# A change to a kernel

A Trainium2 kernel in raw Bass. Each change is traced through the code before it is run; then its result is given, and at the end why.

## The inputs

From the reference program:

~~~python
kernel_name = 'mk_adaln_d1_jaxref_r8_a32c88'
~~~

The reference program's inputs, by name, type and shape:

~~~text
L0_attn_hidden_states: float32 [4, 512, 512]
L0_attn_Wq: float32 [4096, 512]
L0_attn_Wkr: float32 [512, 512]
L0_attn_Wdk: float32 [512, 512]
L0_attn_Wupk: float32 [512, 512]
L0_attn_Wupv: float32 [1024, 512]
L0_attn_Wo: float32 [512, 4096]
L0_ffn_router_weight: float32 [64, 512]
L0_ffn_router_bias: float32 [64]
L0_ffn_expert_bias: float32 [64, 512]
L0_c: float32 [4, 512]
L0_wmod: float32 [512, 3072]
~~~

## The kernel

This version passes the check below. Parts that the changes do not touch are left out, as marked.

~~~python
from contextlib import ExitStack
import numpy as np
import concourse.bass as bass
from concourse import mybir
F32 = mybir.dt.float32
F32R = mybir.dt.float32r
ALU = mybir.AluOpType
ACT = mybir.ActivationFunctionType
P = 128
BATCH, SEQ, HID = 4, 512, 512
HEADS, KV, HD = 32, 8, 128
GROUP = HEADS // KV
LOW = 64
ROPE_HALF = 32
EXPERTS = 64
CH = HID // P
QT = SEQ // P
TILES = BATCH * QT
UNITS = KV * BATCH
ALL = UNITS * GROUP
SHARED = BATCH - 1
# ... lines 22 to 24 left out
KVC = NOPE + HD
CAUSAL = P * QT * (QT + 1) // 2
# ... lines 27 to 29 left out
LOWEST = -3e38
# ... lines 31 to 33 left out
FIRST_CHUNKS = CHUNKS[4:]
FIRST = len(FIRST_CHUNKS)
SUB = 32
SUBS = P // SUB
# ... lines 38 to 40 left out
EARLY_TILES = SHARED * QT
# ... lines 42 to 51 left out
def passes(a, b):
    return [(a[0], b[1]), (a[1], b[0]), (a[0], b[0])]
# ... lines 54 to 73 left out
def build(nc, A, out):
    ctx = ExitStack()
    with ctx:
        F_RING, W_RING = 5, 4
        base = (nc.sbuf_base + 63) // 64 * 64
        class Region:
            def __init__(self, start):
                self.at = start
            def take(self, name, shape, dt=F32):
                t = nc.alloc_sbuf_tensor_at(name, shape, dt, offset=self.at)
                self.at += (4 * int(np.prod(shape[1:])) + 31) // 32 * 32
                return t
        whole = Region(base)
        ident = whole.take("ident", [P, P])
        cos_t = whole.take("cos_t", [P, SEQ])
        cos_k = whole.take("cos_k", [P, SEQ])
        sin_t = whole.take("sin_t", [P, SEQ])
        mask = whole.take("mask", [P, SEQ])
        y = whole.take("y", [P, TILES, HID])
        modT = whole.take("modT", [P, 2, CH, BATCH])
        stage = [whole.take(f"stage{i}", [P, HID]) for i in range(2)]
        hi_start = whole.at
        lo_start = hi_start + 4 * BATCH * CH * SEQ
# ... lines 97 to 121 stand in the diff
        probs = whole.take("probs", [P, CAUSAL])
        probs_end = whole.at
        qT1_at = whole.at + 2 * 4 * SEQ
        qT = [[whole.take(f"qT_{p}{i}", [P, SEQ], F32R) for p in ("hi", "lo")] for i in range(2)]
        kT = [whole.take(f"kT_{p}", [P, SEQ], F32R) for p in ("hi", "lo")]
        v = [[whole.take(f"v_{p}{i}", [P, QT, HD], F32R) for p in ("hi", "lo")] for i in range(2)]
        v_end = whole.at
        v1_at = v_end - 2 * 4 * SEQ
        kv_raw = whole.take("kv_raw", [P, SEQ])
        wait_slot = whole.take("wait_slot", [P, QT])
        kv_rot = whole.take("kv_rot", [P, SEQ])
        rot_c = whole.take("rot_c", [P, SEQ])
        rot_s = whole.take("rot_s", [P, SEQ])
        row_min, row_sum, row_inv = (
            [whole.take(f"{n}{i}", [P, QT]) for i in range(2)] for n in ("row_min", "row_sum", "row_inv"))
        router_bias = whole.take("router_bias", [P, EXPERTS])
# ... lines 138 to 141 left out
        modT_end = whole.take("modT_end", [P, 2, CH])
        assert whole.at <= nc.sbuf_usable_end
        hT_bytes = 4 * CH * SEQ
        after0 = Region(lo_start)
        experts = after0.take("experts", [EXPERTS, HID])
        router = after0.take("router", [P, CH, EXPERTS])
        logit, rest, weight = ([after0.take(f"{n}{i}", [P, EXPERTS]) for i in range(W_RING)]
                               for n in ("logit", "rest", "weight"))
        weightT = [after0.take(f"weightT{i}", [EXPERTS, P]) for i in range(W_RING)]
        assert after0.at <= lo_start + hT_bytes
        after1 = Region(lo_start + hT_bytes)
        after2 = Region(lo_start + 2 * hT_bytes)
        h2 = [(after1 if i < F_RING - 1 else after2).take(f"h2_{i}", [P, HID]) for i in range(F_RING)]
        gate1, shift2, scale2, gate2 = [], [], [], []
        for b in range(SHARED):
            under = Region(hi_start + b * hT_bytes)
            for tiles, n in ((gate1, "gate1"), (shift2, "shift2"), (scale2, "scale2"), (gate2, "gate2")):
                tiles.append(under.take(f"{n}_{b}", [P, HID]))
# ... lines 160 to 166 stand in the diff
        wup_lo = [early.take("wup_lo0", [P, CH, 2 * KVC], F32R)]
        wup_in.append(Region(early.at).take("wup_in1", [P, CH, 2 * KVC]))
        wup_lo.append(early.take("wup_lo1", [P, CH, 2 * KVC], F32R))
        wc_out = [early.take(f"wc_out{i}", [P, 2 * KVC]) for i in range(4)]
        wdk_hi = early.take("wdk_hi", [P, CH, HID], F32R)
        wdk_in = Region(early.at).take("wdk_in", [P, CH, HID])
        wdk = [wdk_hi, early.take("wdk_lo", [P, CH, HID], F32R)]
        assert early.at <= probs_at
        modrow = Region(probs_at).take("modrow", [BATCH, 2, HID])
        under_v1 = Region(v1_at)
        h_raw = [under_v1.take(f"h_raw{i}", [P, SEQ]) for i in range(2)]
        assert under_v1.at <= v_end
# ... lines 179 to 191 left out
        for j, at in enumerate((hi_start + 2 * hT_bytes, lo_start + 2 * hT_bytes,
                                hi_start + 3 * hT_bytes, lo_start + 3 * hT_bytes)):
            wmod.append(Region(at).take(f"wmod{j}", [P, CH, HID]))
        wmod += wmod[0:2]
        bank = {n: ctx.enter_context(nc.psum_tensor(f"bank_{n}", [P, 512], F32))
# ... lines 197 to 201 left out
        vblocks_d = [nc.dram_tensor(f"vblocks{i}", [P, SEQ], F32).ap() for i in range(2)]
        v_raw = kv_raw[:].rearrange("p (i k a) -> p k i a", i=SUBS, a=SUB)
        v_parts = [[w[:].rearrange("p k (i a) -> p k i a", a=SUB) for w in ws] for ws in v]
        blocks_d = [nc.dram_tensor(f"blocks{i}", [P, CAUSAL], F32).ap() for i in range(2)]
        mod_d = nc.dram_tensor("mod_scratch", [4, BATCH, HID], F32).ap()
# ... lines 207 to 210 left out
        wmod_v = A["wmod"].rearrange("(c p) (j n) -> j p c n", p=P, n=HID)
        LAST_UNIT = UNITS - 1
        def q_bank(t):
            return bank["pv" if t < 3 else "s3"]
        def kv_bank(u):
            return bank["o3" if u == 0 else "s2"]
        def pv_bank(t):
# ... lines 218 to 223 stand in the diff
            return probs[:, q_offset(qt):q_offset(qt + 1)]
        def moved(t):
            return t < BY_PE
        def queries(ap, t):
            return ap.rearrange("p (i q a) -> p i q a", i=SUBS, a=SUB) if moved(t) else ap
        def queries_in_order(ap, t):
            return ap.rearrange("p (q i a) -> p i q a", i=SUBS, a=SUB) if moved(t) else ap
# ... lines 231 to 239 left out
        def sem(name):
            return ctx.enter_context(nc.semaphore(name))
# ... lines 242 to 250 left out
        d_tw = [sem(f"d_tw{i}") for i in range(2)]
# ... lines 252 to 254 left out
        d_xin, d_xend, d_router = sem("d_xin"), sem("d_xend"), sem("d_router")
        d_modT = sem("d_modT")
        d_rows = [sem(f"d_rows{b}") for b in range(BATCH)]
        d_out = [sem(f"d_out{i}") for i in range(F_RING)]
# ... lines 259 to 266 left out
        pe_s, pe_qp, pe_pv = sem("pe_s"), sem("pe_qp"), sem("pe_pv")
        act_t, act_exp, act_norm, act_q, act_o = (sem("act_t"), sem("act_exp"), sem("act_norm"), sem("act_q"),
# ... lines 269 to 275 left out
        dve_vt, dve_v, dve_kr, dve_y = sem("dve_vt"), sem("dve_v"), sem("dve_kr"), sem("dve_y")
# ... lines 277 to 311 left out
        def tensor_program(pe):
            def modulation(j):
# ... lines 314 to 318 left out
                for c in range(CH):
                    mm = pe.matmul(ps[0:BATCH, :], c_silu[:, c, :], wmod[j][:, c, :], start=(c == 0), stop=(c == CH - 1))
                mm.then_inc(pe_mod, 1)
            def transpose_modulation():
                pe.wait_ge(dve_mod, MOD_DONE[1])
                pe.wait_ge(d_ident, 16)
                for j in range(2):
                    for c in range(CH):
                        o = (j * CH + c) * BATCH
                        mm = pe.transpose(bank["pv"][:, o:o + BATCH], modrow[:, j, c * P:(c + 1) * P],
                                          ident[0:BATCH, 0:BATCH])
                mm.then_inc(pe_modT, 1)
            def transpose_h(n):
# ... lines 332 to 336 left out
                for j in range(QT):
                    mm = pe.transpose(ps[:, j * P:(j + 1) * P], y[:, QT * b + j, c * P:(c + 1) * P], ident[:])
                mm.then_inc(pe_xt, 1)
            def combine(i):
# ... lines 341 to 346 left out
                for m in range(CH):
                    for k, (down, up) in enumerate(passes(wdk, (wup_hi, wup_lo[n % 2]))):
                        mm = pe.matmul(ps[:, 0:2 * KVC], down[:, m, c * P:(c + 1) * P], up[:, m, :],
# ... lines 350 to 358 left out
            def q_proj(t):
# ... lines 360 to 365 left out
                for c in range(CH):
                    for n, (w, x) in enumerate(passes(wq, hT)):
                        mm = pe.matmul(q_bank(t)[:], w[:, h, c, :], x[:, b * CH + c, :],
                                       start=(c == 0 and n == 0), stop=(c == CH - 1 and n == 2))
                mm.then_inc(pe_qp, 1)
            def k_proj(u):
# ... lines 372 to 375 left out
                for c in range(CH):
                    for n, (w, x) in enumerate(passes(wk, hT)):
                        mm = pe.matmul(kv_bank(u)[:], w[:, c, :], x[:, b * CH + c, :],
                                       start=(c == 0 and n == 0), stop=(c == CH - 1 and n == 2))
                mm.then_inc(pe_k, 1)
            def v_proj(u):
                pe.wait_ge(dve_kr, u + 1)
                if u > 0:
                    pe.wait_ge(dve_s, score_read(GROUP * (u - 1) + 3, 2))
                wait_weights(u, "wv")
                b = place(u)[1]
                for c in range(CH):
                    for n, (w, x) in enumerate(passes(wv, hT)):
                        mm = pe.matmul(kv_bank(u)[:], w[:, c, :], x[:, b * CH + c, :],
                                       start=(c == 0 and n == 0), stop=(c == CH - 1 and n == 2))
                mm.then_inc(pe_v, 1)
            def scores(t, tiles, before=None):
                if tiles[0] == QUERY_ORDER[0]:
                    pe.wait_ge(pool_q, t + 1)
                    if t % GROUP == 0:
                        pe.wait_ge(pool_k, t // GROUP + 1)
                    if t > 0:
                        pe.wait_ge(dve_s, score_read(t - 1, 0))
                    if t >= 2:
                        pe.wait_ge(dve_r, min(t + 2, ALL))
                u, h = t // GROUP, t % GROUP
                for qt in tiles:
# ... lines 403 to 406 left out
                    if qt == 2 and before is not None:
                        tile_waits((wT_copy, before - 3), last=EARLY_TILES - 1)
                    if qt == 1 and before is not None:
                        tile_waits((h2T_copy, before - 1), last=EARLY_TILES - 1)
                    for n, (q, k) in enumerate(passes(qT[t % 2], kT)):
                        mm = pe.matmul(score_bank[qt], q[:, qt * P:(qt + 1) * P], k[:, 0:(qt + 1) * P],
                                       start=(n == 0), stop=(n == 2))
                    mm.then_inc(pe_s, 1)
            def transpose_part(t, n):
# ... lines 416 to 419 left out
                for kb in keys:
                    for qt in reversed(range(kb, QT)):
# ... lines 422 to 424 left out
                        mm = pe.transpose(bank[name][:, o:o + P], row(t, qt)[:, kb * P:(kb + 1) * P], ident[:])
                mm.then_inc(pe_t, 1)
            def values(t):
                u, h = t // GROUP, t % GROUP
                if moved(t):
                    pe.wait_ge(pool_t, 2 * t + 2)
                else:
                    pe.wait_ge(dve_e, len(T_PARTS))
                if h == 0:
                    pe.wait_ge(dve_v, u + 1)
                if t > 0 and moved(t):
# ... lines 436 to 442 stand in the diff
                        else:
                            to, ps = pv_bank(t)[:, kb * P:SEQ], p[:, at:at + size]
                        mm = pe.matmul(to, a[:, kb, :], ps,
                                       start=(kb == 0 and n == 0), stop=(kb == KEY_ORDER[-1] and n == 2))
                mm.then_inc(pe_pv, 1)
            def out_head(t, tiles=range(QT)):
                u, h = t // GROUP, t % GROUP
                last = ALL - 2 if u == LAST_UNIT else GROUP * u + GROUP - 1
# ... lines 451 to 454 left out
                for j in tiles:
                    if h == 0 and u > 0:
                        pe.wait_ge(dve_y, QT * (u - 1) + j + 2)
                    for n, (o, w) in enumerate(passes(heads_out(t), wo)):
                        mm = pe.matmul(bank[f"o{j}"][:], o[:, j * P:(j + 1) * P], w[:, h, :],
                                       start=(h == 0 and n == 0), stop=(t == last and n == 2))
                    if t == last:
                        mm.then_inc(pe_op, 1)
            def ffn_transpose(i, ps):
# ... lines 464 to 484 stand in the diff
                    pe.matmul(bank[ps][:], weightT[i % W_RING][:], experts[:], start=True, stop=True).then_inc(
                        mix_done, 1)
            def tile_waits(*pairs, last=TILES - 1):
                for s, i in pairs:
                    if i >= 0:
                        pe.wait_ge(s, min(i, last) + 1)
            def step(t):
                u, h, n, before = t // GROUP, t % GROUP, ffn_tile(t), ffn_tile(t - 1)
# ... lines 493 to 495 left out
                if t + 3 < ALL:
                    q_proj(t + 3)
                if h == 0 and u + 1 < UNITS:
                    k_proj(u + 1)
                if h == 2 and u + 1 < UNITS:
                    v_proj(u + 1)
                if t >= 2:
                    out_head(t - 2)
                if n is not None:
# ... lines 505 to 511 stand in the diff
                    ffn_transpose(early(n - 1), "s1")
                    tile_waits((bias, n - 2), last=EARLY_TILES - 1)
                    ffn_weights_T(early(n - 3), "s2")
            modulation(0)
            modulation(1)
# ... lines 517 to 561 left out
            pe.wait_ge(dve_mod, MOD_READ[5])
            combine(15)
            transpose_h(15)
            pe.wait_ge(act_comb, COMBINED)
            pe.wait_ge(pool_h, BATCH * CH)
            for t in range(BY_PE):
# ... lines 568 to 573 stand in the diff
                for t in (ALL - 3, ALL - 1, ALL - 2):
# ... lines 575 to 605 stand in the diff
                act.wait_ge(d_wdk, 16)
                for m in range(CH):
                    act.activation(wdk[0][:, m, :], wdk_in[:, m, :], ACT.Copy).then_inc(split_w, 1)
            def split_up(n):
                act.wait_ge(d_wup[n % 2], 16 * (n // 2 + 1))
                if n > 0:
                    act.wait_ge(pe_comb, CH * n)
                act.activation(wup_hi[:], wup_in[n % 2][:], ACT.Copy).then_inc(split_w, 1)
            def combine(i):
# ... lines 615 to 617 left out
                act.activation(wc_out[i % 4][:], bank[COMBINE_BANKS[i]][:, 0:2 * KVC], ACT.Copy).then_inc(act_comb, 1)
            def split_h(n):
# ... lines 620 to 623 left out
                act.activation(hT[0][:, n, :], h_raw[n % 2][:], ACT.Copy).then_inc(act_h, 1)
# ... lines 625 to 627 left out
            def split_first(i):
                hi, _ = chunk_target(FIRST_CHUNKS[i])
                act.wait_ge(d_w[i % 2], first_landed(i))
                act.activation(hi, stage[i % 2][:], ACT.Copy).then_inc(act_w, 1)
            def split_chunk(g, i):
                name = CHUNKS[i]
                hi, _ = chunk_target(name)
# ... lines 635 to 639 left out
                else:
                    counted, past = reader(name)
                    act.wait_ge(counted, past(SHARED * (g + 1) - 1))
                    act.wait_ge(d_ws[name], 32 * (g + 1))
                act.activation(hi, stage[i % 2][:], ACT.Copy).then_inc(act_w, 1)
            def q_split(t):
# ... lines 646 to 648 left out
                act.activation(qT[t % 2][0][:], rot_c[:], ACT.Copy).then_inc(act_q, 1)
            def k_split(u):
                act.wait_ge(pool_ka, u + 1)
                if u > 0:
                    act.wait_ge(pe_s, 4 * GROUP * u)
                act.activation(kT[0][:], kv_raw[:], ACT.Copy).then_inc(act_k, 1)
            def v_split_hi(u):
                act.wait_ge(d_vr[u % 2], 16 * SUBS * (u // 2 + 1))
                if u > 1:
                    act.wait_ge(pe_pv, GROUP * (u - 1))
                act.activation(v_parts[u % 2][0], v_raw, ACT.Copy).then_inc(act_v, 1)
            def exponentials(t, half):
                m = t % 2
                for qt in HALVES[half]:
                    act.wait_ge(dve_s, score_read(t, qt))
                    ins = act.activation(row(t, qt), row(t, qt), ACT.Exp, bias=row_min[m][:, qt:qt + 1], scale=-1.0,
                                         accum_out=row_sum[m][:, qt:qt + 1])
                ins.then_inc(act_exp, 1)
            def normalise(t, half):
                act.wait_ge(dve_ri, 2 * t + half + 1)
                for qt in HALVES[half]:
                    ins = act.activation(row(t, qt), row(t, qt), ACT.Copy, scale=row_inv[t % 2][:, qt:qt + 1])
                ins.then_inc(act_norm, 1)
            def split_part_hi(n):
                at, size = part_range(n)
                act.wait_ge(pe_t, n + 1)
# ... lines 675 to 685 stand in the diff
                               ACT.Copy).then_inc(act_o, 1)
            def ffn_h2T(i, ps):
                if 0 <= i < TILES:
# ... lines 689 to 707 stand in the diff
                if 0 <= i < TILES:
                    s, w = small[i % F_RING], i % W_RING
# ... lines 710 to 726 stand in the diff
                if n is not None:
                    ffn_exp(early(n - 3))
                exponentials(t + 1, 0)
# ... lines 730 to 735 stand in the diff
                    q_split(t + 3)
                for g, i in pieces(t):
                    split_chunk(g, i)
                if n is not None:
                    ffn_h2T(early(n - 1), "s1")
                    ffn_weights_copy(early(n - 3), "s2")
            act.dma_start(c_in[:], A["c"]).then_inc(d_c, 16)
            act.dma_start(ident[:], A["ident"]).then_inc(d_ident, 16)
            act.wait_ge(d_c, 16)
            act.activation(c_exp[:], c_in[:], ACT.Exp, scale=-1.0).then_inc(act_pro, 1)
# ... lines 746 to 796 left out
            combine(15)
            split_h(15)
            q_split(2)
            act.wait_ge(pe_comb, COMBINED)
            for s in d_wc:
# ... lines 802 to 830 stand in the diff
                dve.wait_ge(pe_mod, j + 1)
                where = modrow[:, j % 2, :]
                if j in (2, 3):
                    dve.wait_ge(pe_modT, 1)
                if j >= 4:
# ... lines 836 to 838 left out
                elif j in (1, 4):
                    dve.tensor_scalar(where, ps[0:BATCH, :], 1.0, None, ALU.add).then_inc(dve_mod, 1)
                else:
                    if j == 5:
                        dve.wait_ge(dve_mod, MOD_DONE[2])
                    dve.tensor_scalar(gate_a[:], ps[0:BATCH, :], 0.0, 2.0, ALU.is_ge, ALU.mult).then_inc(dve_mod, 1)
                    dve.wait_ge(dve_mod, MOD_READ[j] - 1)
                    dve.scalar_tensor_tensor(out=gate_b[:], in0=gate_a[:], scalar=-1.0, in1=ps[0:BATCH, :],
                                             op0=ALU.add, op1=ALU.mult).then_inc(dve_mod, 1)
# ... lines 848 to 850 left out
                    dve.scalar_tensor_tensor(out=where, in0=gate_a[:], scalar=-1.0, in1=gate_b[:],
                                             op0=ALU.add, op1=ALU.mult).then_inc(dve_mod, 1)
            def transpose_modulation():
                dve.wait_ge(pe_modT, 1)
                dve.tensor_copy(modT[:].rearrange("p j c b -> p (j c b)"),
                                bank["pv"][:, 0:2 * CH * BATCH]).then_inc(dve_pro, 1)
# ... lines 857 to 872 left out
            def modulate_h(n):
# ... lines 874 to 880 left out
                dve.tensor_scalar(h_raw[n % 2][:], ps[:], modT[:, 1, c, b:b + 1], modT[:, 0, c, b:b + 1],
                                  ALU.mult, ALU.add).then_inc(dve_h, 1)
# ... lines 883 to 912 left out
            def v_split_lo(u):
                dve.wait_ge(act_v, u + 1)
                hi, lo = v_parts[u % 2]
# ... lines 916 to 930 left out
            def split_part_lo(n):
                at, size = part_range(n)
# ... lines 933 to 935 left out
            def transpose_blocks(t):
                if t > 0:
                    dve.wait_ge(d_tw[(t - 1) % 2], 16 * ((t - 1) // 2 + 1))
                dve.wait_ge(act_norm, 2 * t + 1)
                for qt in QUERY_ORDER:
# ... lines 941 to 944 left out
                    ins = dve.transpose(blocks_v[:, qt:qt + 3 * whole_keys - 2:3], keys[:, 0:whole_keys])
                    if qt == 3:
                        dve.transpose(blocks_v[:, KEY_OFFSET[3] // P], keys[:, 3])
                ins.then_inc(dve_tp, 1)
            def o_split_lo(t):
                hi, lo = heads_out(t)
                dve.wait_ge(act_o, turn(t) + 1)
                dve.tensor_tensor(queries_in_order(lo, t), queries(pv_bank(t)[:], t),
                                  queries_in_order(hi.bitcast(F32), t), ALU.subtract).then_inc(dve_o, 1)
            def add_out(u, tiles=range(QT)):
                for j in tiles:
# ... lines 956 to 958 left out
                    dve.tensor_tensor(y[:, i, :], ps[:], y[:, i, :], ALU.add).then_inc(dve_y, 1)
            def gate_out(j):
                dve.wait_ge(pe_op, QT * LAST_UNIT + j + 1)
                dve.wait_ge(residual, j + 1)
                dve.tensor_tensor(x_end[j][:], bank[f"o{j}"][:], gate1[BATCH - 1][:], ALU.mult).then_inc(dve_y, 1)
            def ffn_x1(i):
                if 0 <= i < TILES:
# ... lines 966 to 969 left out
                    else:
                        dve.wait_ge(dve_y, QT * LAST_UNIT + i - EARLY_TILES + 2)
                        add = x_end[i - EARLY_TILES]
                    dve.tensor_tensor(y[:, i, :], y[:, i, :], add[:], ALU.add).then_inc(x1, 1)
            def ffn_stats(i):
                if 0 <= i < TILES:
                    m = i % F_RING
                    dve.wait_ge(x1, i + 1)
                    if i >= F_RING:
                        dve.wait_ge(mixed, i - F_RING + 1)
# ... lines 980 to 982 left out
            def norm_ready(i):
                if i in (0, F_RING - 1):
                    dve.wait_ge(pe_qp, GROUP * last_unit(1 if i == 0 else 2) + GROUP)
                if i >= F_RING:
                    dve.wait_ge(d_out[i % F_RING], 16 * (i // F_RING))
            def ffn_norm(i):
                if 0 <= i < TILES:
                    m = i % F_RING
                    norm_ready(i)
# ... lines 992 to 1005 stand in the diff
                    s = small[i % F_RING]
                    dve.wait_ge(bias, i + 1)
                    dve.tensor_scalar(s[:, 5:6], s[:, 4:5], -1.0, None, ALU.mult).then_inc(minus_max, 1)
            def ffn_largest(i):
                if 0 <= i < TILES:
                    s, w = small[i % F_RING], i % W_RING
                    dve.wait_ge(exp_done, i + 1)
                    dve.reciprocal(s[:, 7:8], s[:, 6:7])
                    dve.max(top8[i % F_RING][:], logit[w][:]).then_inc(top_done, 1)
            def ffn_replace(i):
                if 0 <= i < TILES:
                    w = i % W_RING
                    dve.wait_ge(top_done, i + 1)
                    if i >= W_RING:
                        dve.wait_ge(weighed, i - W_RING + 1)
                    dve.match_replace(rest[w][:], top8[i % F_RING][:], logit[w][:], 0.0).then_inc(replaced, 1)
            def ffn_choose(i):
                if 0 <= i < TILES:
                    w = i % W_RING
                    dve.wait_ge(replaced, i + 1)
                    dve.tensor_tensor(rest[w][:], logit[w][:], rest[w][:], ALU.subtract).then_inc(chosen, 1)
            def ffn_weigh(i):
                if 0 <= i < TILES:
                    s, w = small[i % F_RING], i % W_RING
                    dve.wait_ge(chosen, i + 1)
                    if i >= W_RING:
                        dve.wait_ge(wT, i - W_RING + 1)
# ... lines 1033 to 1039 left out
            def ffn_out(i, ps, whole=False):
                if 0 <= i < TILES:
# ... lines 1042 to 1044 left out
                    dve.scalar_tensor_tensor(out=h2[m][:], in0=h2[m][:], scalar=small[m][:, 8:9], in1=bank[ps][:],
                                             op0=ALU.mult, op1=ALU.add).then_inc(mixed, 1)
                    if whole:
                        dve.wait_ge(mixed, i + 1)
                        done = 2 * (i - EARLY_TILES - 1)
                        dve.tensor_tensor(h2[m][:], h2[m][:], gate2[b][:], ALU.mult).then_inc(dve_end, 1)
                        dve.wait_ge(dve_end, done + 1)
                        dve.tensor_tensor(h2[m][:], h2[m][:], y[:, i, :], ALU.add).then_inc(dve_end, 1)
# ... lines 1053 to 1140 left out
            q_rope(2)
            modulate_h(15)
            dve.wait_ge(act_h, BATCH * CH)
            dve.wait_ge(pool_h, BATCH * CH)
            dve.wait_ge(act_comb, COMBINED)
# ... lines 1146 to 1154 stand in the diff
                gate_out(i - EARLY_TILES)
# ... lines 1156 to 1162 stand in the diff
            begin(b)
# ... lines 1164 to 1176 stand in the diff
            ffn_out(d, "o3", whole=True)
        def pool_program(pool):
            def statistics(b):
                s = slice(QT * b, QT * b + QT)
                pool.wait_ge(dve_ln, 2 * (b + 1))
# ... lines 1182 to 1189 left out
            def split_piece(name, slot, event):
                hi, lo = chunk_target(name)
                pool.wait_ge(act_w, event + 1)
                pool.tensor_tensor(lo, stage[slot][:], hi.bitcast(F32), ALU.subtract).then_inc(pool_w, 1)
# ... lines 1194 to 1196 left out
            def q_split(t):
                hi, lo = qT[t % 2]
                pool.wait_ge(act_q, t + 1)
                pool.tensor_tensor(lo[:], rot_c[:], hi[:].bitcast(F32), ALU.subtract).then_inc(pool_q, 1)
            def split_moved_lo(t):
# ... lines 1202 to 1208 stand in the diff
                pool.tensor_tensor(kv_raw[:], kv_raw[:], kv_rot[:], ALU.add).then_inc(pool_ka, 1)
            def k_split(u):
                pool.wait_ge(act_k, u + 1)
                pool.tensor_tensor(kT[1][:], kv_raw[:], kT[0][:].bitcast(F32), ALU.subtract).then_inc(pool_k, 1)
            def clear_y(b):
                pool.wait_ge(pe_xt, CH * (b + 1))
                m = pool.memset(y[:, QT * b:QT * b + QT, :], 0.0)
                if b == BATCH - 1:
                    m.then_inc(dve_y, 1)
            def ffn_gate(i):
                b, j = i // QT, i % QT
                if 0 <= i < EARLY_TILES:
                    pool.wait_ge(d_rows[b], 64)
                    pool.wait_ge(dve_y, QT * last_unit(b) + j + 2)
                    pool.tensor_tensor(y[:, i, :], y[:, i, :], gate1[b][:], ALU.mult).then_inc(gated, 1)
            def add_x(j):
                i = EARLY_TILES + j
                pool.wait_ge(d_rows[BATCH - 1], 64)
                pool.wait_ge(dve_y, QT * (LAST_UNIT - 1) + j + 2)
                pool.tensor_tensor(y[:, i, :], y[:, i, :], gate1[BATCH - 1][:], ALU.mult).then_inc(gated, 1)
# ... lines 1229 to 1231 left out
            def ffn_stats(i):
                if 0 <= i < TILES:
                    m = i % F_RING
# ... lines 1235 to 1237 left out
                    pool.tensor_tensor(small[m][:, 3:4], small[m][:, 2:3], minus_half[:], ALU.pow).then_inc(root, 1)
            def ffn_offset(i):
                s = small[i % F_RING]
                pool.wait_ge(root, i + 1)
                pool.tensor_scalar(s[:, 2:3], s[:, 0:1], s[:, 3:4], -1.0, ALU.mult, ALU.mult).then_inc(offset, 1)
            def ffn_norm(i):
# ... lines 1244 to 1252 stand in the diff
                if 0 <= i < TILES:
                    b, m = i // QT, i % F_RING
                    pool.wait_ge(mixed, i + 1)
                    pool.tensor_tensor(h2[m][:], h2[m][:], gate2[b][:], ALU.mult).then_inc(gated2, 1)
                    pool.wait_ge(gated2, i + 1)
                    pool.tensor_tensor(h2[m][:], h2[m][:], y[:, i, :], ALU.add).then_inc(out_done, 1)
            def step(t):
                u, h, n, before = t // GROUP, t % GROUP, ffn_tile(t), ffn_tile(t - 1)
# ... lines 1261 to 1264 left out
                if h == 2 and u + 1 < UNITS:
# ... lines 1266 to 1332 left out
        def sync_program(sp):
# ... lines 1334 to 1346 left out
            def load_piece(g, name, slot):
                to = stage[slot]
                if name.startswith("wo"):
                    src = A["wo"][bass.ts(g * GROUP + int(name[2]), P), :]
                    sp.dma_start(to[:], src).then_inc(d_w[slot], 16)
                elif name.startswith("wq"):
                    src = A["wq"][bass.ts(g * GROUP + int(name[2]), P), :]
                    sp.dma_start(to[:], src).then_inc(d_w[slot], 16)
                elif name == "wv":
                    src = wc_rows[bass.ts(g, P), :].rearrange("p (c k) -> p c k", c=CH)[:, :, NOPE:KVC]
                    sp.dma_start(to[:].rearrange("p (c k) -> p c k", c=CH), src).then_inc(d_w[slot], 16)
# ... lines 1358 to 1389 left out
            def store_blocks(t):
                sp.wait_ge(dve_tp, t + 1)
                if t >= 2:
                    sp.wait_ge(d_tr[t % 2], 16 * SUBS * (t // 2))
                sp.dma_start(blocks_d[t % 2], blocks[:]).then_inc(d_tw[t % 2], 16)
            def store_values(u):
                sp.wait_ge(dve_vt, u + 1)
                if u >= 2:
                    sp.wait_ge(d_vr[u % 2], 16 * SUBS * (u // 2))
                sp.dma_start(vblocks_d[u % 2], kv_raw[:]).then_inc(d_vw[u % 2], 16)
            def load_values(u):
                sp.wait_ge(d_vw[u % 2], 16 * (u // 2 + 1))
                rows = vblocks_d[u % 2].rearrange("(i b) (j x) -> j b i x", b=SUB, j=SUBS)
                for j in range(SUBS):
                    to = kv_raw[j * SUB:(j + 1) * SUB, :].rearrange("p (i x) -> p i x", i=SUBS)
# ... lines 1405 to 1415 stand in the diff
                    sp.wait_ge(pe_qp, GROUP * last_unit(b) + GROUP)
                else:
                    sp.wait_ge(out_done, QT)
                for n in rows:
                    to = (gate1, shift2, scale2, gate2)[n][b]
                    sp.dma_start(to[:], mod_d[n, b:b + 1, :].broadcast_to([P, HID])).then_inc(d_rows[b], 16)
            def load_experts():
                sp.wait_ge(pe_qp, GROUP * last_unit(0) + GROUP)
                sp.dma_start(experts[:], A["eb"]).then_inc(d_router, 16)
                sp.dma_start(router[:], A["rw"]).then_inc(d_router, 16)
                sp.dma_start(router_bias[:], A["rb"].broadcast_to([P, EXPERTS])).then_inc(d_router, 16)
            def ffn_load(i):
                if 0 <= i < TILES:
# ... lines 1429 to 1432 left out
                    sp.dma_start(x_in[:], x_rows[i]).then_inc(d_xin, 16)
                    if i // QT + 1 < SHARED:
                        load_rows(i // QT + 1, [i % QT])
            def load_columns():
                for n in range(2):
                    src = mod_d[1 + n, BATCH - 1, :].rearrange("(c p) -> p c", p=P)
                    sp.dma_start(modT_end[:, n, :], src, allow_slow_non_contiguous=True).then_inc(d_modT, 16)
            def load_end(j):
                sp.wait_ge(out_done, 2 * QT)
                sp.dma_start(x_end[j][:], x_rows[EARLY_TILES + j]).then_inc(d_xend, 16)
            def store_out(i):
                if 0 <= i < TILES:
                    if i <= EARLY_TILES:
                        sp.wait_ge(out_done, i + 1)
                    else:
                        sp.wait_ge(dve_end, 2 * (i - EARLY_TILES))
                    sp.dma_start(out_rows[i], h2[i % F_RING][:]).then_inc(d_out[i % F_RING], 16)
# ... lines 1450 to 1540 left out
    def lay(a, shape=None):
# ... lines 1542 to 1578 left out
~~~

## The check

Each version is built for the chip and then run in the instruction-level simulator with its race detector on. The run must end, and the outputs must be finite and agree with the reference within bounds. A version can fail by a data race, a semaphore race, a deadlock, NaN or inf, wrong values, a read of memory that it has not written, or a refusal by the build. The simulator fills memory that was never written with NaN and refuses most reads of bytes that still belong to an earlier tile.

## Change 1, to the kernel above

~~~diff
--- before.py
+++ after.py
@@ -97,25 +97,23 @@
         hT = [whole.take(f"hT_{p}", [P, BATCH * CH, SEQ], F32R) for p in ("hi", "lo")]
         wq_at = whole.at
         wq = [whole.take(f"wq_{p}", [P, GROUP, CH, HD], F32R) for p in ("hi", "lo")]
-        wk_at = whole.at
         wk = [whole.take(f"wk_{p}", [P, CH, HD], F32R) for p in ("hi", "lo")]
         wv = [whole.take(f"wv_{p}", [P, CH, HD], F32R) for p in ("hi", "lo")]
         wo_at = whole.at
-        PT_end, OT_end = [], []
-        for at, p in ((wq_at, "hi"), (wq_at + 4 * GROUP * CH * HD, "lo")):
-            under_wq = Region(at)
-            PT_end.append(under_wq.take(f"PT_end_{p}", [P, CAUSAL], F32R))
-            OT_end.append(under_wq.take(f"OT_end_{p}", [P, SEQ], F32R))
-            assert under_wq.at <= at + 4 * GROUP * CH * HD
-        under_wk = Region(wk_at)
-        OT_late = [under_wk.take(f"OT_late_{p}", [P, SEQ], F32R) for p in ("hi", "lo")]
-        assert under_wk.at <= wo_at
+        under_w = Region(wq_at)
+        PT_end, PT_late, OT_end, OT_late = [], [], [], []
+        for ws, n, size in ((PT_end, "PT_end", CAUSAL), (OT_end, "OT_end", SEQ), (OT_late, "OT_late", SEQ)):
+            for p in ("hi", "lo"):
+                ws.append(under_w.take(f"{n}_{p}", [P, size], F32R))
+        PT_late.append(under_w.take("PT_late_lo", [P, CAUSAL], F32R))
+        assert under_w.at <= wo_at
         wo = [whole.take(f"wo_{p}", [P, GROUP, HID], F32R) for p in ("hi", "lo")]
         shared = whole.at
         OT = [whole.take(f"OT_{p}", [P, SEQ], F32R) for p in ("hi", "lo")]
         PT_hi = whole.take("PT_hi", [P, CAUSAL], F32R)
         PT = [PT_hi, whole.take("PT_lo", [P, CAUSAL], F32R)]
         PT_raw = whole.take("PT_raw", [P, CAUSAL])
+        blocks_at = whole.at
         blocks = whole.take("blocks", [P, CAUSAL])
         blocks_v = blocks[:].rearrange("p (j s a) -> p s j a", j=SUBS, a=SUB)
         probs_at = whole.at
@@ -160,7 +158,12 @@
         for tiles in (gate1, shift2, scale2, gate2):
             tiles.append(tiles[0])
         x_end = [gate1[1], shift2[1], scale2[1], gate2[1]]
-        x_in, h2T = stage[0], stage[1]
+        x_in = stage[0]
+        h2T_end = [Region(probs_at + 4 * HID * i).take(f"h2T_end{i}", [P, HID]) for i in range(2)]
+        h2T_end += [Region(blocks_at + 4 * HID * i).take(f"h2T_end{2 + i}", [P, HID]) for i in range(2)]
+        normal_end = [gate1[2], shift2[2], scale2[2], gate2[2]]
+        PT_late_raw = Region(hi_start + SHARED * hT_bytes).take("PT_late_raw", [P, CAUSAL])
+        PT_late.insert(0, Region(lo_start + SHARED * hT_bytes).take("PT_late_hi", [P, CAUSAL], F32R))
         early = Region(wo_at)
         wup_hi = early.take("wup_hi", [P, CH, 2 * KVC], F32R)
         wup_in = [Region(early.at).take("wup_in0", [P, CH, 2 * KVC])]
@@ -218,6 +221,12 @@
             return bank["pv" if moved(t) else "s3"]
         def heads_out(t):
             return [w[:] for w in (OT if t < ALL - 2 else OT_late if moved(t) else OT_end)]
+        def parts_of(t):
+            return PT if t < ALL - 2 else PT_late if moved(t) else PT_end
+        def raw_of(t):
+            return PT_raw if t < ALL - 2 else PT_late_raw
+        def h2T(i):
+            return stage[1] if i < EARLY_TILES else h2T_end[i - EARLY_TILES]
         def turn(t):
             return {ALL - 2: ALL - 1, ALL - 1: ALL - 2}.get(t, t)
         def row(t, qt):
@@ -436,7 +445,7 @@
                     pe.wait_ge(dve_o, t)
                 for kb in KEY_ORDER:
                     at, size = KEY_OFFSET[kb], (QT - kb) * P
-                    for n, (a, p) in enumerate(passes(v[u % 2], PT if moved(t) else PT_end)):
+                    for n, (a, p) in enumerate(passes(v[u % 2], parts_of(t))):
                         if moved(t):
                             to = bank["pv"][:].rearrange("p (i k) -> p i k", i=SUBS)[:, :, kb * SUB:P]
                             ps = p[:].rearrange("p (i k) -> p i k", i=SUBS)[:, :, at // SUBS:(at + size) // SUBS]
@@ -464,21 +473,21 @@
                 if 0 <= i < TILES:
                     pe.wait_ge(shifted if i < EARLY_TILES else normed, i + 1)
                     for c in range(CH):
-                        mm = pe.transpose(bank[ps][:, c * P:(c + 1) * P], h2[i % F_RING][:, c * P:(c + 1) * P],
-                                          ident[:])
+                        rows = h2[i % F_RING] if i < EARLY_TILES else normal_end[i - EARLY_TILES]
+                        mm = pe.transpose(bank[ps][:, c * P:(c + 1) * P], rows[:, c * P:(c + 1) * P], ident[:])
                     mm.then_inc(transposed, 1)
-            def ffn_logits(i, ps):
+            def ffn_logits(i, ps, at=0):
                 if 0 <= i < TILES:
                     pe.wait_ge(h2T_copy, i + 1)
                     pe.wait_ge(d_router, 48)
                     for c in range(CH):
-                        mm = pe.matmul(bank[ps][:, 0:EXPERTS], h2T[:, c * P:(c + 1) * P], router[:, c, :],
+                        mm = pe.matmul(bank[ps][:, at:at + EXPERTS], h2T(i)[:, c * P:(c + 1) * P], router[:, c, :],
                                        start=(c == 0), stop=(c == CH - 1))
                     mm.then_inc(logits_done, 1)
-            def ffn_weights_T(i, ps):
+            def ffn_weights_T(i, ps, at=0):
                 if 0 <= i < TILES:
                     pe.wait_ge(weighed, i + 1)
-                    pe.transpose(bank[ps][0:EXPERTS, 0:P], weight[i % W_RING][:], ident[:]).then_inc(wT, 1)
+                    pe.transpose(bank[ps][0:EXPERTS, at:at + P], weight[i % W_RING][:], ident[:]).then_inc(wT, 1)
             def ffn_mix(i, ps):
                 if 0 <= i < TILES:
                     pe.wait_ge(wT_copy, i + 1)
@@ -505,7 +514,7 @@
                     pe.wait_ge(dve_s, score_read(t + 1, 0))
                     ffn_mix(early(n - 4), "s1")
                     ffn_logits(early(n - 2), "s2")
-                if t > 0:
+                if 0 < t < ALL - 2:
                     values(t - 1)
                 if n is not None:
                     tile_waits((mixed, n - 4), last=EARLY_TILES - 1)
@@ -568,6 +577,7 @@
                 step(t)
             for n in range(len(T_PARTS)):
                 transpose_part(BY_PE, n)
+            values(ALL - 3)
             values(ALL - 1)
             values(ALL - 2)
             for j in range(QT):
@@ -575,31 +585,24 @@
                     out_head(t, [j])
             a, b, c, d = range(EARLY_TILES, TILES)
             ffn_transpose(a, "pv")
-            ffn_logits(a, "s2")
+            ffn_transpose(b, "s3")
+            ffn_logits(a, "s2", 0)
             tile_waits((h2T_copy, a))
-            ffn_transpose(b, "pv")
-            tile_waits((bias, a))
-            ffn_logits(b, "s2")
+            ffn_transpose(c, "pv")
+            ffn_logits(b, "s2", EXPERTS)
             tile_waits((h2T_copy, b))
-            ffn_transpose(c, "pv")
-            ffn_weights_T(a, "s1")
-            tile_waits((bias, b))
-            ffn_logits(c, "s2")
+            ffn_transpose(d, "s3")
+            ffn_weights_T(a, "s1", 0)
+            ffn_logits(c, "s2", 2 * EXPERTS)
             pe.wait_ge(dve_y, QT * UNITS - 3 + 1)
             ffn_mix(a, "o0")
-            tile_waits((h2T_copy, c))
-            ffn_transpose(d, "pv")
-            tile_waits((wT_copy, a))
-            ffn_weights_T(b, "s1")
-            tile_waits((bias, c))
-            ffn_logits(d, "s2")
+            ffn_weights_T(b, "s1", P)
+            ffn_logits(d, "s2", 3 * EXPERTS)
             pe.wait_ge(dve_y, QT * UNITS + 1)
             ffn_mix(b, "o1")
-            tile_waits((wT_copy, b))
-            ffn_weights_T(c, "s1")
+            ffn_weights_T(c, "s1", 2 * P)
             ffn_mix(c, "o2")
-            tile_waits((wT_copy, c))
-            ffn_weights_T(d, "s1")
+            ffn_weights_T(d, "s1", 3 * P)
             ffn_mix(d, "o3")
         def scalar_program(act):
             def split_down():
@@ -675,11 +678,11 @@
                 act.activation(PT_end[0][:, at:at + size], bank[T_PARTS[n][0]][:, 0:size], ACT.Copy).then_inc(act_e, 1)
             def split_moved_hi(t):
                 act.wait_ge(d_tr[t % 2], 16 * SUBS * (t // 2 + 1))
-                if t > 0:
+                if 0 < t < ALL - 2:
                     act.wait_ge(pe_pv, t)
                 for half in range(2):
                     at = slice(half * CAUSAL // 2, (half + 1) * CAUSAL // 2)
-                    act.activation(PT[0][:, at], PT_raw[:, at], ACT.Copy).then_inc(act_t, 1)
+                    act.activation(parts_of(t)[0][:, at], raw_of(t)[:, at], ACT.Copy).then_inc(act_t, 1)
             def o_split_hi(t):
                 act.wait_ge(pe_pv, turn(t) + 1)
                 act.activation(queries_in_order(heads_out(t)[0], t), queries(pv_bank(t)[:], t),
@@ -689,19 +692,20 @@
                     act.wait_ge(transposed, i + 1)
                     if i > 0:
                         act.wait_ge(logits_done, i)
-                    act.activation(h2T[:], bank[ps][:], ACT.Copy).then_inc(h2T_copy, 1)
+                    act.activation(h2T(i)[:], bank[ps][:], ACT.Copy).then_inc(h2T_copy, 1)
             def ffn_normal(i):
                 s, m = small[i % F_RING], i % F_RING
-                act.wait_ge(d_out[m], 16 * (i // F_RING))
+                act.wait_ge(out_done, EARLY_TILES)
                 act.wait_ge(offset, i - EARLY_TILES + 1)
-                act.activation(h2[m][:], y[:, i, :], ACT.Identity, bias=s[:, 2:3], scale=s[:, 3:4]).then_inc(normed, 1)
+                act.activation(normal_end[i - EARLY_TILES][:], y[:, i, :], ACT.Identity, bias=s[:, 2:3], scale=s[:, 3:4]).then_inc(normed, 1)
             def ffn_modulate(i, ps):
                 act.wait_ge(transposed, i + 1)
-                act.wait_ge(logits_done, i)
                 act.wait_ge(d_modT, 32)
+                if i == EARLY_TILES + 2:
+                    act.wait_ge(d_tw[(ALL - 2) % 2], 16 * (ALL // 2))
                 for c in range(CH):
                     at = slice(c * P, (c + 1) * P)
-                    ins = act.activation(h2T[:, at], bank[ps][:, at], ACT.Identity, bias=modT_end[:, 0, c:c + 1],
+                    ins = act.activation(h2T(i)[:, at], bank[ps][:, at], ACT.Identity, bias=modT_end[:, 0, c:c + 1],
                                          scale=modT_end[:, 1, c:c + 1])
                 ins.then_inc(h2T_copy, 1)
             def ffn_exp(i):
@@ -710,17 +714,18 @@
                     act.wait_ge(minus_max, i + 1)
                     act.activation(logit[w][:], logit[w][:], ACT.Exp, bias=s[:, 5:6], accum_out=s[:, 6:7]).then_inc(
                         exp_done, 1)
-            def ffn_weights_copy(i, ps):
+            def ffn_weights_copy(i, ps, at=0):
                 if 0 <= i < TILES:
                     act.wait_ge(wT, i + 1)
                     if i >= W_RING:
                         act.wait_ge(mix_done, i - W_RING + 1)
-                    act.activation(weightT[i % W_RING][:], bank[ps][0:EXPERTS, 0:P], ACT.Copy).then_inc(wT_copy, 1)
+                    act.activation(weightT[i % W_RING][:], bank[ps][0:EXPERTS, at:at + P], ACT.Copy).then_inc(
+                        wT_copy, 1)
             def step(t):
                 u, h, n = t // GROUP, t % GROUP, ffn_tile(t)
                 if t >= 2:
                     o_split_hi(t - 2)
-                if t > 0:
+                if 0 < t < ALL - 2:
                     split_moved_hi(t - 1)
                 if h == 0:
                     v_split_hi(u)
@@ -730,6 +735,8 @@
                 if h == 2 and u + 1 < UNITS:
                     k_split(u + 1)
                 exponentials(t + 1, 1)
+                if t == ALL - 2:
+                    split_moved_hi(t - 1)
                 normalise(t + 1, 0)
                 normalise(t + 1, 1)
                 if t + 3 < ALL:
@@ -802,29 +809,29 @@
                 act.wait_ge(s, 16 * (COMBINED // 4))
             for t in range(BY_PE):
                 step(t)
-            o_split_hi(ALL - 3)
-            split_moved_hi(ALL - 2)
             for n in range(len(T_PARTS)):
                 split_part_hi(n)
+            split_moved_hi(ALL - 2)
+            o_split_hi(ALL - 3)
             o_split_hi(ALL - 1)
             o_split_hi(ALL - 2)
             a, b, c, d = range(EARLY_TILES, TILES)
             ffn_normal(a)
             ffn_modulate(a, "pv")
             ffn_normal(b)
-            ffn_modulate(b, "pv")
+            ffn_modulate(b, "s3")
             ffn_normal(c)
             ffn_exp(a)
             ffn_modulate(c, "pv")
             ffn_normal(d)
-            ffn_weights_copy(a, "s1")
+            ffn_weights_copy(a, "s1", 0)
             ffn_exp(b)
-            ffn_modulate(d, "pv")
-            ffn_weights_copy(b, "s1")
+            ffn_modulate(d, "s3")
+            ffn_weights_copy(b, "s1", P)
             ffn_exp(c)
-            ffn_weights_copy(c, "s1")
+            ffn_weights_copy(c, "s1", 2 * P)
             ffn_exp(d)
-            ffn_weights_copy(d, "s1")
+            ffn_weights_copy(d, "s1", 3 * P)
         def vector_program(dve):
             def keep_modulation(j):
                 ps = bank["o0" if j % 2 == 0 else "o1"]
@@ -992,14 +999,14 @@
                     dve.wait_ge(root, i + 1)
                     dve.tensor_scalar(h2[m][:], y[:, i, :], small[m][:, 0:1], small[m][:, 3:4],
                                       ALU.subtract, ALU.mult).then_inc(normed, 1)
-            def ffn_bias(i, ps):
+            def ffn_bias(i, ps, at=0):
                 if 0 <= i < TILES:
                     s, w = small[i % F_RING], i % W_RING
                     dve.wait_ge(logits_done, i + 1)
                     if i >= W_RING:
                         dve.wait_ge(chosen, i - W_RING + 1)
                     dve.wait_ge(d_router, 48)
-                    dve.tensor_tensor_reduce(logit[w][:], bank[ps][:, 0:EXPERTS], router_bias[:], 1.0, LOWEST,
+                    dve.tensor_tensor_reduce(logit[w][:], bank[ps][:, at:at + EXPERTS], router_bias[:], 1.0, LOWEST,
                                              ALU.add, ALU.max, s[:, 4:5]).then_inc(bias, 1)
             def ffn_minus_max(i):
                 if 0 <= i < TILES:
@@ -1146,9 +1153,9 @@
             transpose_blocks(0)
             for t in range(BY_PE):
                 step(t)
-            o_split_lo(ALL - 3)
             for n in range(len(T_PARTS)):
                 split_part_lo(n)
+            o_split_lo(ALL - 3)
             o_split_lo(ALL - 1)
             o_split_lo(ALL - 2)
             def begin(i):
@@ -1156,7 +1163,7 @@
                 ffn_x1(i)
                 ffn_stats(i)
             def add_bias(i):
-                ffn_bias(i, "s2")
+                ffn_bias(i, "s2", (i - EARLY_TILES) * EXPERTS)
                 ffn_minus_max(i)
             a, b, c, d = range(EARLY_TILES, TILES)
             begin(a)
@@ -1164,13 +1171,13 @@
             begin(c)
             add_bias(a)
             begin(d)
+            add_bias(b)
             ffn_top(a)
-            add_bias(b)
+            add_bias(c)
             ffn_top(b)
-            add_bias(c)
             ffn_out(a, "o0")
+            add_bias(d)
             ffn_top(c)
-            add_bias(d)
             ffn_out(b, "o1", whole=True)
             ffn_top(d)
             ffn_out(c, "o2", whole=True)
@@ -1202,7 +1209,8 @@
                 for half in range(2):
                     at = slice(half * CAUSAL // 2, (half + 1) * CAUSAL // 2)
                     pool.wait_ge(act_t, 2 * t + half + 1)
-                    pool.tensor_tensor(PT[1][:, at], PT_raw[:, at], PT[0][:, at].bitcast(F32),
+                    hi, lo = parts_of(t)
+                    pool.tensor_tensor(lo[:, at], raw_of(t)[:, at], hi[:, at].bitcast(F32),
                                        ALU.subtract).then_inc(pool_t, 1)
             def k_rope(u):
                 pool.wait_ge(dve_kr, u + 1)
@@ -1244,9 +1252,11 @@
                 if 0 <= i < TILES:
                     b, m = i // QT, i % F_RING
                     pool.wait_ge(normed, i + 1)
+                    rows = h2[m]
                     if i >= EARLY_TILES:
-                        pool.wait_ge(transposed, i + 1)
-                    pool.tensor_tensor(h2[m][:], h2[m][:], scale2[b][:], ALU.mult).then_inc(scaled, 1)
+                        pool.wait_ge(d_out[m], 16 * (i // F_RING))
+                        rows = normal_end[i - EARLY_TILES]
+                    pool.tensor_tensor(h2[m][:], rows[:], scale2[b][:], ALU.mult).then_inc(scaled, 1)
                     pool.wait_ge(scaled, i + 1)
                     pool.tensor_tensor(h2[m][:], h2[m][:], shift2[b][:], ALU.add).then_inc(shifted, 1)
             def ffn_out(i):
@@ -1405,11 +1415,13 @@
                     sp.dma_start(to, rows[j]).then_inc(d_vr[u % 2], 16)
             def load_transposed(t):
                 sp.wait_ge(d_tw[t % 2], 16 * (t // 2 + 1))
-                if t > 0:
+                if t == ALL - 2:
+                    sp.wait_ge(pe_qp, ALL)
+                elif t > 0:
                     sp.wait_ge(pool_t, 2 * t)
                 rows = blocks_d[t % 2].rearrange("(i b) (j x) -> j b i x", b=SUB, j=SUBS)
                 for j in range(SUBS):
-                    to = PT_raw[j * SUB:(j + 1) * SUB, :].rearrange("p (i x) -> p i x", i=SUBS)
+                    to = raw_of(t)[j * SUB:(j + 1) * SUB, :].rearrange("p (i x) -> p i x", i=SUBS)
                     sp.dma_start(to, rows[j]).then_inc(d_tr[t % 2], 16)
             def load_rows(b, rows=range(4)):
                 if b < SHARED:
~~~

### Trace

1. Hunks in order.
- Layout: `PT_end`, `OT_end`, `OT_late` and the new `PT_late_lo` are taken from `wq_at`; `blocks_at` is named.
- `h2T_end` goes over `probs` and `blocks`, `normal_end` over batch 2's row tiles, and `PT_late_raw` and `PT_late_hi` over batch 3 of `hT`.
- Helpers `parts_of`, `raw_of` and `h2T` are added.
- PE: `values(125)` moves behind `transpose_part`. The tail transposes alternate `pv` and `s3`; logits and weight transposes get column offsets in `s2` and `s1`; several waits go.
- ACT: `split_moved_hi(125)` moves later, the tail is reordered, and the waits of `ffn_normal` and `ffn_modulate` change.
- DVE: `o_split_lo(125)` goes behind `split_part_lo`; bias offsets and order change.
- Pool: the late parts are used, and `ffn_norm` reads `normal_end`. SP: `load_transposed(126)` waits on `pe_qp` and writes `PT_late_raw`.

2. Space. From `wq_at` to `wo_at`: 2·8192 + 2·2048 + 2·2048 = 24576 B. CAUSAL is 1280, so a part takes 5120 B. The takes are 10240 + 4096 + 4096 + 5120 = 23552 B, and the assertion holds. `h2T_end` pairs take 4096 B of a 5120 B buffer. `PT_late_raw` and `PT_late_hi` take 5120 B of 8192 B.

3. Can the late buffers overwrite live weights or `hT`? `load_transposed(126)` has `sp.wait_ge(pe_qp, ALL)`, that is 128, after `q_proj(127)` at PE step 124. `k_proj(31)` (step 120) and `v_proj(31)` (step 122) come before it, and the Trainium skill's TensorE page says matmuls complete in program order. `PT_late_hi` is written by ACT after `d_tr[0]`, and `PT_late_lo` by Pool after `act_t`, both downstream of that load. `PT_end` follows `pe_t`, later still. Batch 2's row tiles end where batch 3's region begins. Closed.

4. Does dropping `pool_t >= 252` before load 126 mix counts on `d_tr[0]`? Load 125 precedes it on SP and waits `pool_t >= 250`, so the split of 124, the previous user of `d_tr[0]`, is over. Then `d_tr[0]` goes from 64·63 to 64·64, and ACT waits for 64·64. `PT_raw` still holds 125, but 126 lands elsewhere. Closed.

5. `values(125)` runs after the steps. It waits `pool_t >= 252`, fed by `split_moved_hi(125)` at ACT step 126, whose `pe_pv >= 125` is met by `values(124)` in PE step 125. For `pv` it waits `dve_o >= 125`, from `o_split_lo(124)` in DVE step 126. `split_moved_hi(125)` now sits behind `exponentials(127, 1)`, which waits only for scores; no printed line makes those scores need `values(125)`. `out_head(124)` is before `values(125)` on PE, so `OT` is free when `o_split_hi(125)` sees `pe_pv >= 126`.

6. Tail cycle? PE: transposes, 125, 127, 126. ACT: part splits, moved 126, outputs 125, 127, 126. DVE: part splits, then the same outputs. `values(127)` waits `dve_e`, whose splits precede `o_split_lo(125)` on DVE. `values(126)` waits `dve_o >= 126`, from 125's split, which needs only `values(125)`. `split_moved_hi(126)` waits on its DMA, not on PE output. No cycle. The waits inside `transpose_part` are left out.

7. `normal_end` reuses `gate1[2]` and its three neighbours. `act.wait_ge(out_done, EARLY_TILES)` is 12: tile 11's multiply by `gate2[2]`, and behind it the scale, shift and gate reads it depends on, have completed. Row tiles of batch 3 are `tiles[0]`, and `x_end` is index 1, so neither is touched. Could Pool reach `ffn_norm(12)` before `ffn_out(11)` and hang? That order is left out. `h2[m]` is first written by Pool after `d_out[m]`: tile 12 needs 32 on slot 2 (tiles 2, 7), tile 15 needs 48 on slot 0 (0, 5, 10). PE now reads `normal_end`, so the removed `transposed` wait guards nothing.

8. `h2T_end`. Probs: `ffn_modulate(12)` follows `o_split_hi(126)`, hence `pe_pv >= 128`, after the last probs transposes. Blocks: the last store is t = 126, giving `d_tw[0]` = 16·64; ACT waits `16 * (ALL // 2)` = 1024 at tile 14, and tile 15 follows on the same queue. Each buffer is used once, so the dropped `logits_done` wait is unneeded.

9. Transpose banks. `ffn_transpose(c, "pv")` follows the wait for `h2T_copy` of a; d on `s3` follows that of b. The output of 127 in `s3` is read by o splits before the last `out_head` calls; their own waits are left out.

10. `s1`: is `ffn_weights_T(b)` ordered behind the copy of a? `ffn_mix(a)` between them waits `wT_copy` of a; mixes b and c do the same for c and d. Columns reach 512. Closed.

11. `s2`: `ffn_logits(c)` follows `ffn_weights_T(a)`, which waits `weighed` of a, after `add_bias(b)` on DVE. Logits d follows `weighed` of b, after `add_bias(c)`. But is `ffn_logits(b)` ordered behind `ffn_bias(a)`? The removed `tile_waits((bias, a))` was the direct wait; nothing printed replaces it. Columns are 0:64 and 64:128, so bytes are disjoint. `start=True` clears the bits over the bank but not data, and group a is complete, so values stand. The skill's PSUM page does call simultaneous access to one bank and quadrant an error whatever the columns.

12. Can the two overlap in time? Between logits a and b, PE runs `ffn_transpose(c)`, waiting for `normed` of c. That needs DVE `begin(c)`, then Pool's root and offset, then ACT. DVE goes from `begin(c)` straight to `add_bias(a)`, a 64-column instruction, while Pool, ACT and four transposes still stand before logits b. Overlap is improbable, though no semaphore forbids it.

13. End order. DVE add_bias(b) needs logits b, before PE's `weights_T(a)`. `top(a)` frees `weights_T(a)`, then logits c, then `add_bias(c)`. `top(b)` needs `exp(b)`, behind `weights_copy(a)`, which is free. `out(a)` needs mix a. Logits d needs `modulate(d)`, after `exp(b)`. `exp(c)` follows copy b, and `exp(d)` follows copy c. Every chain goes forward. Logit ring slots 0 to 3 wait `chosen` only up to tile 11.

14. No certain fault stands. The riskiest new access is logits b in `s2` beside bias a: disjoint columns close it for bytes, and the `normed` chain keeps it apart in time, but a detector working by bank order would refuse it. The late-parts overlay is closed by `sp.wait_ge(pe_qp, ALL)`. A pass is the forecast, with a bank conflict as the main alternative.

Verdict before the run: it passes the check (chance of passing: 73 in 100).

### Result

The version failed with a data race.

~~~text
PsumBankConflict: PSUM bank conflict (core 0): PE WRITE(bank_s2) and the earlier DVE READ(bank_s2) both use PSUM bank 1, partitions 0-31, and nothing orders them: the earlier instruction is DVE instruction #3358 and engine PE is only synchronized with DVE instructions through #3357.
Prior Instruction I-20269 : DVE TENSOR_TENSOR_REDUCE_ADD_MAX wait:S[d_router]>=48 out=[dt.float32@logit0_123_set:[[64, 128], [1, 64]], dt.float32@small2_106_set+4:[[9, 128], [1, 1]]] in=[dt.float32@bank_s2_set:[[512, 128], [1, 64]], dt.float32@router_bias_103_set:[[64, 128], [1, 64]], -300000000000000000000000000000000000000, 1] isa_opcode=174 verify=True op_name=TENSOR_TENSOR_REDUCE_ADD_MAX rd1_en=True subdim=0 shape=CustomDveShape.TTSS imm2=0.0 row=2 perf_max=0 stateful=False 
Current Instruction I-15272 :  PE Matmult wait:S[d_router]>=48 out=[dt.float32@bank_s2_set+64:[[512, 128], [1, 64]]] in=[dt.float32@router_122_set:[[256, 128], [1, 64]], dt.float32@h2T_end1_157_set:[[512, 128], [1, 128]]] start_tensor_calc=True stop_tensor_calc=False tile_size=(128, 128) tile_position=(0, 0) 
~~~

## Trying a fix

Steps 11 and 12 already found it: `bank_s2` columns 64 on are logits b, and the DVE read of columns 0 to 63, #3358, is bias a. PE is ordered only through #3357, so the removed wait on `bias` must return directly before `ffn_logits(b, "s2", EXPERTS)`.

~~~diff
--- before.py
+++ after.py
@@ -590,4 +590,5 @@
             tile_waits((h2T_copy, a))
             ffn_transpose(c, "pv")
+            tile_waits((bias, a))
             ffn_logits(b, "s2", EXPERTS)
             tile_waits((h2T_copy, b))
~~~

The wait asks for `bias` at 13, which bias a itself raises. `add_bias(a)` needs logits a and `begin(c)`, neither behind logits b, so no cycle appears. Logits c and d already follow bias b and c through `weighed`, and the weight transposes in `s1` follow the copies through `ffn_mix`. PE had reached logits b, so the hang feared in step 7 did not occur. Left-out waits in the unrun tail remain the risk. Chance of passing: 88 in 100.

The patched version passed the check.

The run confirms that the restored wait cures the race; the patched version was not run on a chip. The column offsets in `s2` and `s1` stay, and the overlap of logits b with bias a is given up. "Must return directly before" is too strong: the same wait before `ffn_transpose(c, "pv")` would order the pair too, since `begin(c)` and `add_bias(a)` do not need that transpose.

## Why change 1 failed

The rule goes by bank and 32-partition quadrant, as the Trainium skill's PSUM page states, so column offsets cannot stand in for an order. Before the change `tile_waits((bias, a))` supplied that order. PE's last knowledge of DVE likely comes from `begin(c)`, through `normed`. The hazard is real on a chip: the page measures `PSUM_COLLISION` and wrong reads for overlapping accesses at disjoint columns too.

The trace in hindsight. Step 11 found the deleted wait and quoted the bank rule. Step 12 then set it aside: "Overlap is improbable, though no semaphore forbids it." It took an estimate of how long Pool, ACT and four transposes last for an order. Step 14 repeated this and forecast a pass while saying that a detector working by bank order would refuse it.

The printed code was enough to ask for the wait, though the order of Pool's tail, which feeds `normed` through `offset`, is left out; the message settles that this chain stops short of the bias. DVE runs `begin(c)` and then `add_bias(a)`, so a signal derived from `begin(c)` cannot cover the bias. The `normed` wait in `ffn_transpose(d, "s3")`, fed by an ACT instruction behind `ffn_exp(a)`, would cover it, but stands after `ffn_logits(b, "s2", EXPERTS)`. The check includes bank conflicts in its races.

Recounted, these numbers of steps 2, 4, 7 and 8 hold: 23552 of 24576 B, `d_tr` at 64·64, `d_tw` at 1024, `d_out` at 32 and 48. The patched version leaves the order for logits c and d and for `s1` as steps 10 and 11 argued it, and passed.

To carry over. When a change packs several tiles' results into columns of one PSUM bank and drops the waits between them, check every cross-engine pair that shares a 32-partition quadrant of that bank for a semaphore chain that covers the access itself. Neither disjoint columns nor a chain from the instruction just before it is enough.
